# A change to a kernel

A Trainium2 kernel in Tile for eight cores. Each change is traced through the code before it is run; then its result is given, and at the end why.

## The inputs

From the reference program:

~~~python
kernel_name = 'mk_flamingo_gated_d1_seqx_r4_ee90e2'
~~~

The reference program's inputs, by name, type and shape, before any split over the cores:

~~~text
x: bfloat16 [4, 1024, 256]
ctx_1024: bfloat16 [4, 77, 256]
mask_BxSxS2_ff0: bfloat16 [4, 1024, 77]
g_xattn: bfloat16 [1]
g_ffn: bfloat16 [1]
L0_xattn_Wq: bfloat16 [256, 256]
L0_xattn_Wk: bfloat16 [256, 256]
L0_xattn_Wv: bfloat16 [256, 256]
L0_ffn_P_w: bfloat16 [64, 256]
L0_ffn_U1: bfloat16 [12, 64]
L0_ffn_U2: bfloat16 [12, 64]
L0_ffn_U3: bfloat16 [12, 64]
L0_ffn_W1: bfloat16 [12, 256, 256]
L0_ffn_W2: bfloat16 [12, 256, 256]
L0_ffn_b2: bfloat16 [12, 256]
~~~

## The kernel

This version passes the check below. Lines that stand in the diff are not repeated here, as marked.

~~~python
import concourse.bass as bass
import concourse.tile as tile
from concourse import mybir
from concourse.masks import make_identity
F32 = mybir.dt.float32
BF16 = mybir.dt.bfloat16
# ... lines 7 to 12 stand in the diff
    return {
        "x": (q, h, None),
        "ctx_1024": (q, None, None),
        "mask_BxSxS2_ff0": (q, h, None),
        "L0_ffn_W1": (q, h, None),
        "L0_ffn_W2": (q, h, None),
    }
def kernel(tc, ins, outs):
    nc = tc.nc
    out = outs[0]
    x, ctx, mask = ins["x"], ins["ctx_1024"], ins["mask_BxSxS2_ff0"]
    wq, wk, wv = ins["L0_xattn_Wq"], ins["L0_xattn_Wk"], ins["L0_xattn_Wv"]
# ... lines 25 to 316 stand in the diff
~~~

## The check

Each version is built for the chip and then run in the instruction-level simulator with its race detector on. The run must end, and the outputs must be finite and agree with the reference within bounds. A version can fail by a data race, a semaphore race, a deadlock, NaN or inf, wrong values, a read of memory that it has not written, or a refusal by the build. The simulator fills memory that was never written with NaN and refuses most reads of bytes that still belong to an earlier tile. Tile gives a tile its slot at its first write; tiles of one tag take their slots in the order in which the code first writes them, while other ready work may be reordered; a deadlock over slots is found when the kernel is built.

## Change 1, to the kernel above

~~~diff
--- before.py
+++ after.py
@@ -7,6 +7,7 @@
 ACT = mybir.ActivationFunctionType
 OP = mybir.AluOpType
 AX = mybir.AxisListType
+ENG = mybir.EngineType
 E, D, TT, NK = 12, 256, 4, 77
 def input_shard_spec():
     q, h = ("core_a", "core_b"), "hbm"
@@ -25,292 +26,400 @@
     pw, w1, w2, b2 = ins["L0_ffn_P_w"], ins["L0_ffn_W1"], ins["L0_ffn_W2"], ins["L0_ffn_b2"]
     us = [ins["L0_ffn_U3"], ins["L0_ffn_U1"], ins["L0_ffn_U2"]]
     with tc.sbuf_pool(name="const", bufs=1) as cp, tc.psum_pool(name="ps", bufs=1) as pp, \
-            tc.tile_pool(name="dram", bufs=1, space=bass.MemoryType.DRAM) as dp:
-        def tile_(shape, dt, name, **kw):
-            return cp.tile(shape, dt, name=name, **kw)
-        ident = tile_([128, 128], BF16, "ident")
+            tc.tile_pool(name="dram", bufs=1, space=bass.MemoryType.DRAM) as dp, \
+            tc.manual_schedule(engines={ENG.PE, ENG.DVE, ENG.Activation, ENG.Pool, ENG.SP}):
+        def T(shape, dt, name):
+            return cp.tile(shape, dt, name=name)
+        def bank(b, shape, dt, name):
+            return pp.tile(shape, dt, name=name, tag=f"b{b}", bufs=1)
+        V, A, P, G = nc.vector, nc.scalar, nc.tensor, nc.gpsimd
+        xv = x[0, :, :].rearrange("(p i) d -> p i d", i=TT)
+        x_sb = T([128, TT, D], BF16, "x_sb")
+        ctx_sb = T([NK, D], BF16, "ctx_sb")
+        wq_sb = T([128, 2, D], BF16, "wq_sb")
+        wk_sb = T([128, 2, D], BF16, "wk_sb")
+        wv_sb = T([128, 2, D], BF16, "wv_sb")
+        mask_sb = T([128, TT, NK], BF16, "mask_sb")
+        u_sb = T([3 * E, 64], BF16, "u_sb")
+        pw_sb = T([64, D], BF16, "pw_sb")
+        b2_sb = T([E, D], BF16, "b2_sb")
+        g_sb = T([128, 2], BF16, "g_sb")
+        w1_sb = T([128, 3, D], BF16, "w1_sb")
+        w2_sb = T([128, 3, D], BF16, "w2_sb")
+        nc.sync.dma_start(out=x_sb[:, 0:2, :], in_=xv[:, 0:2, :])
+        A.dma_start(out=wk_sb[:], in_=wk[:, :].rearrange("(a p) d -> p a d", p=128))
+        nc.sync.dma_start(out=wq_sb[:], in_=wq[:, :].rearrange("(a p) d -> p a d", p=128))
+        A.dma_start(out=ctx_sb[:], in_=ctx[0, :, :])
+        ident = T([128, 128], BF16, "ident")
         make_identity(nc, ident[:])
-        xv = x[0, :, :].rearrange("(p i) d -> p i d", i=TT)
-        mv_ = mask[0, :, :].rearrange("(p i) k -> p i k", i=TT)
-        x_sb = tile_([128, TT, D], BF16, "x_sb")
-        ctx_sb = tile_([NK, D], BF16, "ctx_sb")
-        wq_sb = tile_([128, 2, D], BF16, "wq_sb")
-        wk_sb = tile_([128, 2, D], BF16, "wk_sb")
-        wv_sb = tile_([128, 2, D], BF16, "wv_sb")
-        mask_sb = tile_([128, TT, NK], BF16, "mask_sb")
-        u_sb = tile_([3 * E, 64], BF16, "u_sb")
-        pw_sb = tile_([64, D], BF16, "pw_sb")
-        b2_sb = tile_([E, D], BF16, "b2_sb")
-        g_sb = tile_([128, 2], BF16, "g_sb")
-        w1_sb = tile_([128, 3, D], BF16, "w1_sb")
-        w2_sb = tile_([128, 3, D], BF16, "w2_sb")
-        nc.sync.dma_start(out=x_sb[:, 0:2, :], in_=xv[:, 0:2, :])
-        nc.scalar.dma_start(out=wk_sb[:], in_=wk[:, :].rearrange("(a p) d -> p a d", p=128))
-        nc.sync.dma_start(out=wq_sb[:], in_=wq[:, :].rearrange("(a p) d -> p a d", p=128))
-        nc.scalar.dma_start(out=ctx_sb[:], in_=ctx[0, :, :])
-        nc.gpsimd.dma_start(out=w1_sb[:], in_=w1[:, :, :].rearrange("e o d -> o e d"))
-        nc.scalar.dma_start(out=g_sb[:, 0:1], in_=ins["g_xattn"][0:1].partition_broadcast(128))
+        G.dma_start(out=w1_sb[:], in_=w1[:, :, :].rearrange("e o d -> o e d"))
+        A.dma_start(out=g_sb[:, 0:1], in_=ins["g_xattn"][0:1].partition_broadcast(128))
         nc.sync.dma_start(out=wv_sb[:], in_=wv[:, :].rearrange("(a p) d -> p a d", p=128))
-        nc.sync.dma_start(out=mask_sb[:], in_=mv_)
+        nc.sync.dma_start(out=mask_sb[:], in_=mask[0, :, :].rearrange("(p i) k -> p i k", i=TT))
         nc.sync.dma_start(out=x_sb[:, 2:4, :], in_=xv[:, 2:4, :])
-        nc.gpsimd.dma_start(out=w2_sb[:], in_=w2[:, :, :].rearrange("e o d -> o e d"))
+        G.dma_start(out=w2_sb[:], in_=w2[:, :, :].rearrange("e o d -> o e d"))
         for g in range(3):
-            nc.gpsimd.dma_start(out=u_sb[g * E:(g + 1) * E, :], in_=us[g][:, :])
-        nc.gpsimd.dma_start(out=pw_sb[:], in_=pw[:, :])
+            nc.sync.dma_start(out=u_sb[g * E:(g + 1) * E, :], in_=us[g][:, :])
+        nc.sync.dma_start(out=pw_sb[:], in_=pw[:, :])
         nc.sync.dma_start(out=g_sb[:, 1:2], in_=ins["g_ffn"][0:1].partition_broadcast(128))
         nc.sync.dma_start(out=b2_sb[:], in_=b2[:, :])
-        mhalf = tile_([128, 2], F32, "mhalf")
-        nc.vector.memset(mhalf[:], -0.5)
-        w1a = tile_([128, 8, 3 * D], BF16, "w1a")
-        w2a = tile_([128, 8, 3 * D], BF16, "w2a")
-        every = [tile_([128, 8, D], BF16, f"every{i}") for i in range(TT)]
-        def ps(shape, dt, name, tag, bufs):
-            return pp.tile(shape, dt, name=name, tag=tag, bufs=bufs)
+        mhalf = T([128, 2], F32, "mhalf")
+        V.memset(mhalf[:], -0.5)
+        w1a = T([128, 8, 3 * D], BF16, "w1a")
+        w2a = T([128, 8, 3 * D], BF16, "w2a")
+        every = [T([128, 8, D], BF16, f"every{i}") for i in range(TT)]
+        xc = T([128, TT, D], BF16, "xc")
+        xmean = T([128, TT, 2], F32, "xmean")
+        rs1 = T([128, TT], F32, "rs1")
+        xcT = T([128, TT, 2, 128], BF16, "xcT")
+        x1c = T([128, TT, D], BF16, "x1c")
+        m1 = T([128, TT], F32, "m1")
+        x1T = T([128, 2, TT, 128], BF16, "x1T")
+        cw = T([128, TT, 3, E], BF16, "cw")
+        cT = T([3 * E, TT, 128], BF16, "cT")
+        fac = T([128, TT, 3], F32, "fac")
+        ssq = T([128, TT], F32, "ssq")
+        st = T([128, TT, 6], F32, "st")
+        gt = T([128, 2], F32, "gt")
+        mq = T([128, 2, NK], BF16, "mq")
+        v_sb = T([NK, D + 1], BF16, "v_sb")
+        pu = T([128, 2, 3 * E], BF16, "pu")
+        sm = T([128, TT, NK], F32, "sm")
+        p = T([128, TT, NK], BF16, "p")
+        pT = T([NK, TT, 128], BF16, "pT")
+        nmx = T([128, TT], F32, "nmx")
+        ssum = T([128, TT], F32, "ssum")
+        rsum = T([128, TT], F32, "rsum")
+        sq = T([128, TT, D], BF16, "sq")
+        ve = T([128, TT], F32, "ve")
+        vf = T([128, TT], F32, "vf")
+        t8 = T([128, TT, 3, 8], F32, "t8")
+        zm = T([128, TT, 3, E], F32, "zm")
+        ez = T([128, TT, 3, E], F32, "ez")
+        sel = T([128, TT, 3, E], F32, "sel")
+        den = T([128, TT, 3], F32, "den")
+        live = {}
         with tc.collective(replica_groups=[list(range(8))], sems=2 + TT,
                            shared_outs=[w1a[:], w2a[:]] + [t[:] for t in every]) as cc:
             sems = cc.sems
-            xc = tile_([128, TT, D], BF16, "xc")
-            xmean = tile_([128, TT, 2], F32, "xmean")
-            rs1 = tile_([128, TT], F32, "rs1")
-            xcT = tile_([128, TT, 2, 128], BF16, "xcT")
-            def ln1(h):
+            def ln_stat(i):
+                V.bn_stats(st[:, i, :], x_sb[:, i, :])
+                V.bn_aggr(xmean[:, i, :], st[:, i, :])
+                V.tensor_scalar(xc[:, i, :], x_sb[:, i, :], xmean[:, i, 0:1], None, OP.subtract)
+            def ln_rs(h):
                 sl = slice(2 * h, 2 * h + 2)
+                G.tensor_scalar(ve[:, sl], xmean[:, sl, 1], 1e-5, None, OP.add)
+                G.tensor_tensor(rs1[:, sl], ve[:, sl], mhalf[:], OP.pow)
+            def ln_tr(i, b):
+                if i % 2 == 0:
+                    live["xcT"] = bank(b, [128, 2, 2, 128], BF16, "xcT_ps")
+                for k in range(2):
+                    P.transpose(live["xcT"][:, i % 2, k, :], xc[:, i, k * 128:(k + 1) * 128], ident[:])
+            def ln_evac(h, eng):
+                eng(xcT[:, 2 * h:2 * h + 2], live["xcT"][:])
+            def scores(h, b):
+                live["s"] = bank(b, [128, 2, NK], F32, "s_ps")
+                for j in range(2):
+                    for k in range(2):
+                        P.matmul(live["s"][:, j, :], lhsT=xcT[:, 2 * h + j, k, :], rhs=mq[:, k, :],
+                                 start=(k == 0), stop=(k == 1))
+            def smax(h):
+                for j in range(2):
+                    i = 2 * h + j
+                    V.scalar_tensor_tensor(sm[:, i, :], live["s"][:, j, :], rs1[:, i:i + 1], mask_sb[:, i, :],
+                                           OP.mult, OP.add)
+                V.tensor_reduce(nmx[:, 2 * h:2 * h + 2], sm[:, 2 * h:2 * h + 2, :], AX.X, OP.max, negate=True)
+            def sexp(i):
+                A.activation(p[:, i, :], sm[:, i, :], ACT.Exp, bias=nmx[:, i:i + 1], accum_out=ssum[:, i:i + 1])
+            def ptr(i, b):
+                if i % 2 == 0:
+                    live["pT"] = bank(b, [NK, 2, 128], BF16, "pT_ps")
+                P.transpose(live["pT"][:, i % 2, :], p[:, i, :], ident[:])
+            def ptevac(h, eng):
+                eng(pT[:, 2 * h:2 * h + 2, :], live["pT"][:])
+            def rs(h):
+                V.reciprocal(rsum[:, 2 * h:2 * h + 2], ssum[:, 2 * h:2 * h + 2])
+            def pv(i, b):
+                live["o", i] = bank(b, [128, D + 1], F32, "o_ps")
+                P.matmul(live["o", i][:], lhsT=pT[:, i, :], rhs=v_sb[:], start=True, stop=True)
+            def x1(i):
+                V.scalar_tensor_tensor(x1c[:, i, :], live["o", i][:, 0:D], rsum[:, i:i + 1], xc[:, i, :],
+                                       OP.mult, OP.add)
+            def mean1(i):
+                V.scalar_tensor_tensor(m1[:, i:i + 1], live["o", i][:, D:D + 1], rsum[:, i:i + 1],
+                                       xmean[:, i, 0:1], OP.mult, OP.add)
+            def square(i):
+                A.activation(sq[:, i, :], x1c[:, i, :], ACT.Square, accum_out=ssq[:, i:i + 1])
+            def rstd2(h):
+                sl = slice(2 * h, 2 * h + 2)
+                G.tensor_scalar(vf[:, sl], ssq[:, sl], 1.0 / D, 1e-5, OP.mult, OP.add)
+                G.tensor_tensor(fac[:, sl, 1], vf[:, sl], mhalf[:], OP.pow)
+            def x1tr(i, b):
+                if i % 2 == 0:
+                    live["x1T"] = bank(b, [128, 2, 2, 128], BF16, "x1T_ps")
+                for k in range(2):
+                    P.transpose(live["x1T"][:, k, i % 2, :], x1c[:, i, k * 128:(k + 1) * 128], ident[:])
+            def x1evac(h, eng):
+                eng(x1T[:, :, 2 * h:2 * h + 2, :], live["x1T"][:])
+            def zmm(h, b):
+                live["z"] = bank(b, [128, 2, 3, E], F32, "z_ps")
+                for j in range(2):
+                    for k in range(2):
+                        P.matmul(live["z"][:, j], lhsT=x1T[:, k, 2 * h + j, :], rhs=pu[:, k, :],
+                                 start=(k == 0), stop=(k == 1))
+            def top(h):
+                sl = slice(2 * h, 2 * h + 2)
+                z = live["z"]
+                for j in range(2):
+                    for g in range(3):
+                        V.max(t8[:, 2 * h + j, g, :], z[:, j, g, :])
+                V.tensor_tensor(zm[:, sl], z[:], t8[:, sl, :, 0:1].to_broadcast([128, 2, 3, E]), OP.subtract)
+                V.tensor_tensor(sel[:, sl], z[:], t8[:, sl, :, 2:3].to_broadcast([128, 2, 3, E]), OP.is_ge)
+            def rexp(h):
                 for i in range(2 * h, 2 * h + 2):
-                    st = tile_([128, 6], F32, f"st{i}")
-                    nc.vector.bn_stats(st[:], x_sb[:, i, :])
-                    nc.vector.bn_aggr(xmean[:, i, :], st[:])
-                    nc.vector.tensor_scalar(xc[:, i, :], x_sb[:, i, :], xmean[:, i, 0:1], None, OP.subtract)
-                ve = tile_([128, 2], F32, f"ve{h}")
-                nc.gpsimd.tensor_scalar(ve[:], xmean[:, sl, 1], 1e-5, None, OP.add)
-                nc.gpsimd.tensor_tensor(rs1[:, sl], ve[:], mhalf[:], OP.pow)
-                pt = ps([128, 2, 2, 128], BF16, "xcT_ps", "tr", 2)
-                for j in range(2):
-                    for k in range(2):
-                        nc.tensor.transpose(pt[:, j, k, :], xc[:, 2 * h + j, k * 128:(k + 1) * 128], ident[:])
-                nc.vector.tensor_copy(xcT[:, sl], pt[:])
-            ctxT = tile_([128, 2, NK + 1], BF16, "ctxT")
-            pt = ps([128, 2, NK + 1], BF16, "ctxT_ps", "tr", 2)
-            for k in range(2):
-                nc.tensor.transpose(pt[:, k, 0:NK], ctx_sb[:, k * 128:(k + 1) * 128], ident[0:NK, 0:NK])
-            nc.scalar.copy(ctxT[:, :, 0:NK], pt[:, :, 0:NK])
-            wk2 = ps([128, 2, D], F32, "wk2", "mm", 2)
-            for m in range(2):
-                for k in range(2):
-                    nc.tensor.matmul(wk2[:, m, :], lhsT=wk_sb[:, k, m * 128:(m + 1) * 128], rhs=wq_sb[:, k, :],
-                                     start=(k == 0), stop=(k == 1))
-            gt_w = tile_([128, 2, D], BF16, "gt_w")
-            nc.scalar.mul(gt_w[:], wk2[:], 1.0 / 16.0)
-            ln1(0)
-            mq_ps = ps([128, 2, NK], F32, "mq_ps", "mm", 2)
-            for m in range(2):
-                for k in range(2):
-                    nc.tensor.matmul(mq_ps[:, m, :], lhsT=gt_w[:, k, m * 128:(m + 1) * 128], rhs=ctxT[:, k, 0:NK],
-                                     start=(k == 0), stop=(k == 1))
-            mq = tile_([128, 2, NK], BF16, "mq")
-            nc.vector.tensor_copy(mq[:], mq_ps[:])
-            def wgather(src, dst, n, eng):
-                loc = tile_([128, 3, 2, 128], BF16, f"wloc{n}")
-                pt = ps([128, 3, 2, 128], BF16, f"wloc_ps{n}", "tr", 2)
+                    A.activation(ez[:, i], zm[:, i], ACT.Exp, scale=fac[:, i, 1:2])
+            def combine(h):
+                sl = slice(2 * h, 2 * h + 2)
+                V.tensor_tensor(sel[:, sl], sel[:, sl], ez[:, sl], OP.mult)
+                V.tensor_reduce(den[:, sl], sel[:, sl], AX.X, OP.add)
+                V.reciprocal(den[:, sl], den[:, sl])
+                V.tensor_tensor(den[:, sl], den[:, sl], fac[:, sl, :], OP.mult)
+                V.tensor_tensor(cw[:, sl], sel[:, sl], den[:, sl].unsqueeze(3).to_broadcast([128, 2, 3, E]), OP.mult)
+            def ctr(h, b):
+                live["cT"] = bank(b, [3 * E, 2, 128], BF16, "cT_ps")
+                for j in range(2):
+                    P.transpose(live["cT"][:, j, :], cw[:, 2 * h + j].rearrange("p g e -> p (g e)"), ident[:])
+            def ctevac(h, eng):
+                eng(cT[:, 2 * h:2 * h + 2, :], live["cT"][:])
+            def bounce_out(h, g):
+                cd = dp.tile([E, 256], BF16, name=f"cd{h}{g}")
+                nc.sync.dma_start(out=cd[:],
+                                  in_=cT[g * E:(g + 1) * E, 2 * h:2 * h + 2, :].rearrange("e i t -> e (i t)"))
+                return cd
+            def bounce_in(h, g, cd):
+                cb = T([128, E, 256], BF16, f"cb{h}{g}")
+                nc.sync.dma_start(out=cb[:], in_=cd[:].partition_broadcast(128))
+                return cb
+            def wtr(src, n, b):
+                live["w", n] = bank(b, [128, 3, 2, 128], BF16, f"wloc_ps{n}")
                 for e in range(3):
                     for k in range(2):
-                        nc.tensor.transpose(pt[:, e, k, :], src[:, e, k * 128:(k + 1) * 128], ident[:])
-                eng(loc[:], pt[:])
+                        P.transpose(live["w", n][:, e, k, :], src[:, e, k * 128:(k + 1) * 128], ident[:])
+            def wevac(n, dst, eng):
+                loc = T([128, 3, 2, 128], BF16, f"wloc{n}")
+                eng(loc[:], live["w", n][:])
                 inc = cc.remote_dma_broadcast_einops(dst[:], loc[:].rearrange("p e k o -> p (e k o)"),
                                                      remote_sem=sems[n], repeat="R p f -> S p R f")
                 cc.wait_inc(sems[n], inc, acquire=[dst[:]])
-            wgather(w1_sb, w1a, 0, nc.scalar.copy)
-            gt = tile_([128, 2], F32, "gt")
-            for g in range(2):
-                nc.scalar.activation(gt[:, g:g + 1], g_sb[:, g:g + 1], ACT.Tanh)
-            wvT = tile_([128, 2, D], BF16, "wvT")
-            pt = ps([128, 2, D], BF16, "wvT_ps", "tr", 2)
+            ln_stat(0)
+            ln_stat(1)
+            ln_rs(0)
+            ln_tr(0, 0)
+            ctxT = T([128, 2, NK + 1], BF16, "ctxT")
+            ct_ps = bank(6, [128, 2, NK + 1], BF16, "ctxT_ps")
+            for k in range(2):
+                P.transpose(ct_ps[:, k, 0:NK], ctx_sb[:, k * 128:(k + 1) * 128], ident[0:NK, 0:NK])
+            wk2 = bank(5, [128, 2, D], F32, "wk2")
+            for m in range(2):
+                for k in range(2):
+                    P.matmul(wk2[:, m, :], lhsT=wk_sb[:, k, m * 128:(m + 1) * 128], rhs=wq_sb[:, k, :],
+                             start=(k == 0), stop=(k == 1))
+            ln_tr(1, 0)
+            A.copy(ctxT[:, :, 0:NK], ct_ps[:, :, 0:NK])
+            gt_w = T([128, 2, D], BF16, "gt_w")
+            A.mul(gt_w[:, 0, :], wk2[:, 0, :], 1.0 / 16.0)
+            V.tensor_scalar(gt_w[:, 1, :], wk2[:, 1, :], 1.0 / 16.0, None, OP.mult)
+            wvT = T([128, 2, D], BF16, "wvT")
+            wv_ps = bank(7, [128, 2, D], BF16, "wvT_ps")
             for k in range(2):
                 for h in range(2):
-                    nc.tensor.transpose(pt[:, k, h * 128:(h + 1) * 128], wv_sb[:, h, k * 128:(k + 1) * 128], ident[:])
-            nc.scalar.copy(wvT[:], pt[:])
-            v_ps = ps([NK, D], F32, "v_ps", "mm", 2)
+                    P.transpose(wv_ps[:, k, h * 128:(h + 1) * 128], wv_sb[:, h, k * 128:(k + 1) * 128], ident[:])
+            mq_ps = bank(2, [128, 2, NK], F32, "mq_ps")
+            for m in range(2):
+                for k in range(2):
+                    P.matmul(mq_ps[:, m, :], lhsT=gt_w[:, k, m * 128:(m + 1) * 128], rhs=ctxT[:, k, 0:NK],
+                             start=(k == 0), stop=(k == 1))
+            ln_evac(0, V.tensor_copy)
+            V.tensor_copy(mq[:], mq_ps[:])
+            A.copy(wvT[:], wv_ps[:])
+            wtr(w1_sb, 0, 6)
+            scores(0, 1)
+            v_ps = bank(5, [NK, D], F32, "v_ps")
             for k in range(2):
-                nc.tensor.matmul(v_ps[:], lhsT=ctxT[:, k, 0:NK], rhs=wvT[:, k, :], start=(k == 0), stop=(k == 1))
-            vst = tile_([NK, 6], F32, "vst")
-            vmv = tile_([NK, 2], F32, "vmv")
-            nc.vector.bn_stats(vst[:], v_ps[:])
-            nc.vector.bn_aggr(vmv[:], vst[:])
-            v_sb = tile_([NK, D + 1], BF16, "v_sb")
-            nc.vector.tensor_scalar(v_sb[:, 0:D], v_ps[:], vmv[:, 0:1], gt[0:NK, 0:1], OP.subtract, OP.mult)
-            nc.vector.tensor_scalar(v_sb[:, D:D + 1], vmv[:, 0:1], gt[0:NK, 0:1], None, OP.mult)
-            x1c = tile_([128, TT, D], BF16, "x1c")
-            m1 = tile_([128, TT], F32, "m1")
-            x1T = tile_([128, 2, TT, 128], BF16, "x1T")
-            cw = tile_([128, TT, 3, E], BF16, "cw")
-            cT = tile_([3 * E, TT, 128], BF16, "cT")
-            fac = tile_([128, TT, 3], F32, "fac")
-            nc.vector.tensor_copy(fac[:], gt[:, 1:2].unsqueeze(2).to_broadcast([128, TT, 3]))
-            ssq = tile_([128, TT], F32, "ssq")
-            def attention(h):
-                sl = slice(2 * h, 2 * h + 2)
-                s_ps = ps([128, 2, NK], F32, "s_ps", "mm", 2)
-                sm = tile_([128, 2, NK], F32, f"sm{h}")
-                for j in range(2):
-                    for k in range(2):
-                        nc.tensor.matmul(s_ps[:, j, :], lhsT=xcT[:, 2 * h + j, k, :], rhs=mq[:, k, :],
-                                         start=(k == 0), stop=(k == 1))
-                for j in range(2):
-                    i = 2 * h + j
-                    nc.vector.scalar_tensor_tensor(sm[:, j, :], s_ps[:, j, :], rs1[:, i:i + 1], mask_sb[:, i, :],
-                                                   OP.mult, OP.add)
-                nmx = tile_([128, 2], F32, f"nmx{h}")
-                nc.vector.tensor_reduce(nmx[:], sm[:], AX.X, OP.max, negate=True)
-                p = tile_([128, 2, NK], BF16, f"p{h}")
-                ssum = tile_([128, 2], F32, f"ssum{h}")
-                for j in range(2):
-                    nc.scalar.activation(p[:, j, :], sm[:, j, :], ACT.Exp, bias=nmx[:, j:j + 1],
-                                         accum_out=ssum[:, j:j + 1])
-                rsum = tile_([128, 2], F32, f"rsum{h}")
-                nc.vector.reciprocal(rsum[:], ssum[:])
-                pt = ps([NK, 2, 128], BF16, "pT_ps", "tr", 2)
-                for j in range(2):
-                    nc.tensor.transpose(pt[:, j, :], p[:, j, :], ident[:])
-                pT = tile_([NK, 2, 128], BF16, f"pT{h}")
-                nc.vector.tensor_copy(pT[:], pt[:])
-                for j in range(2):
-                    i = 2 * h + j
-                    o_ps = ps([128, D + 1], F32, "o_ps", "mm", 2)
-                    nc.tensor.matmul(o_ps[:], lhsT=pT[:, j, :], rhs=v_sb[:], start=True, stop=True)
-                    nc.vector.scalar_tensor_tensor(x1c[:, i, :], o_ps[:, 0:D], rsum[:, j:j + 1], xc[:, i, :],
-                                                   OP.mult, OP.add)
-                    sq = tile_([128, D], BF16, "sq", bufs=2)
-                    nc.scalar.activation(sq[:], x1c[:, i, :], ACT.Square, accum_out=ssq[:, i:i + 1])
-                    nc.vector.scalar_tensor_tensor(m1[:, i:i + 1], o_ps[:, D:D + 1], rsum[:, j:j + 1],
-                                                   xmean[:, i, 0:1], OP.mult, OP.add)
-                ve = tile_([128, 2], F32, f"vf{h}")
-                nc.gpsimd.tensor_scalar(ve[:], ssq[:, sl], 1.0 / D, 1e-5, OP.mult, OP.add)
-                nc.gpsimd.tensor_tensor(fac[:, sl, 1], ve[:], mhalf[:], OP.pow)
-                pt = ps([128, 2, 2, 128], BF16, "x1T_ps", "tr", 2)
-                for j in range(2):
-                    for k in range(2):
-                        nc.tensor.transpose(pt[:, k, j, :], x1c[:, 2 * h + j, k * 128:(k + 1) * 128], ident[:])
-                nc.vector.tensor_copy(x1T[:, :, sl, :], pt[:])
-            def route(h):
-                sl = slice(2 * h, 2 * h + 2)
-                z = ps([128, 2, 3, E], F32, "z_ps", "mm", 2)
-                for j in range(2):
-                    for k in range(2):
-                        nc.tensor.matmul(z[:, j], lhsT=x1T[:, k, 2 * h + j, :], rhs=pu[:, k, :],
-                                         start=(k == 0), stop=(k == 1))
-                t8 = tile_([128, 2, 3, 8], F32, f"t8_{h}")
-                for j in range(2):
-                    for g in range(3):
-                        nc.vector.max(t8[:, j, g, :], z[:, j, g, :])
-                zm = tile_([128, 2, 3, E], F32, f"zm{h}")
-                nc.vector.tensor_tensor(zm[:], z[:], t8[:, :, :, 0:1].to_broadcast([128, 2, 3, E]), OP.subtract)
-                ez = tile_([128, 2, 3, E], F32, f"ez{h}")
-                for j in range(2):
-                    i = 2 * h + j
-                    nc.scalar.activation(ez[:, j], zm[:, j], ACT.Exp, scale=fac[:, i, 1:2])
-                sel = tile_([128, 2, 3, E], F32, f"sel{h}")
-                nc.vector.tensor_tensor(sel[:], z[:], t8[:, :, :, 2:3].to_broadcast([128, 2, 3, E]), OP.is_ge)
-                nc.vector.tensor_tensor(sel[:], sel[:], ez[:], OP.mult)
-                den = tile_([128, 2, 3], F32, f"den{h}")
-                nc.vector.tensor_reduce(den[:], sel[:], AX.X, OP.add)
-                nc.vector.reciprocal(den[:], den[:])
-                nc.vector.tensor_tensor(den[:], den[:], fac[:, sl, :], OP.mult)
-                nc.vector.tensor_tensor(cw[:, sl], sel[:], den[:].unsqueeze(3).to_broadcast([128, 2, 3, E]), OP.mult)
-                pt = ps([3 * E, 2, 128], BF16, "cT_ps", "tr", 2)
-                for j in range(2):
-                    nc.tensor.transpose(pt[:, j, :], cw[:, 2 * h + j].rearrange("p g e -> p (g e)"), ident[:])
-                nc.vector.tensor_copy(cT[:, sl, :], pt[:])
-            def bounce(h, g, n):
-                cd = dp.tile([E, 256], BF16, name=f"cd{h}{g}")
-                nc.sync.dma_start(out=cd[:], in_=cT[g * E:(g + 1) * E, 2 * h:2 * h + 2, :].rearrange("e i t -> e (i t)"))
-                cb = tile_([128, E, 256], BF16, f"cb{h}{g}")
-                nc.sync.dma_start(out=cb[:], in_=cd[:].partition_broadcast(128))
-                return cb
-            attention(0)
-            ln1(1)
-            uT = tile_([64, 3 * E], BF16, "uT")
-            pt = ps([64, 3 * E], BF16, "uT_ps", "tr", 2)
-            nc.tensor.transpose(pt[:], u_sb[:], ident[0:3 * E, 0:3 * E])
-            nc.scalar.copy(uT[:], pt[:])
-            pu_ps = ps([128, 2, 3 * E], F32, "pu_ps", "mm", 2)
+                P.matmul(v_ps[:], lhsT=ctxT[:, k, 0:NK], rhs=wvT[:, k, :], start=(k == 0), stop=(k == 1))
+            wevac(0, w1a, A.copy)
+            smax(0)
+            A.activation(gt[:, 0:1], g_sb[:, 0:1], ACT.Tanh)
+            sexp(0)
+            sexp(1)
+            vst = T([NK, 6], F32, "vst")
+            vmv = T([NK, 2], F32, "vmv")
+            V.bn_stats(vst[:], v_ps[:])
+            V.bn_aggr(vmv[:], vst[:])
+            V.tensor_scalar(v_sb[:, 0:D], v_ps[:], vmv[:, 0:1], gt[0:NK, 0:1], OP.subtract, OP.mult)
+            V.tensor_scalar(v_sb[:, D:D + 1], vmv[:, 0:1], gt[0:NK, 0:1], None, OP.mult)
+            wtr(w2_sb, 1, 7)
+            ptr(0, 0)
+            ptr(1, 0)
+            rs(0)
+            ptevac(0, V.tensor_copy)
+            pv(0, 1)
+            pv(1, 2)
+            ln_stat(2)
+            x1(0)
+            square(0)
+            x1(1)
+            square(1)
+            rstd2(0)
+            x1tr(0, 0)
+            uT = T([64, 3 * E], BF16, "uT")
+            u_ps = bank(6, [64, 3 * E], BF16, "uT_ps")
+            P.transpose(u_ps[:], u_sb[:], ident[0:3 * E, 0:3 * E])
+            x1tr(1, 0)
+            A.copy(uT[:], u_ps[:])
+            pu_ps = bank(5, [128, 2, 3 * E], F32, "pu_ps")
             for m in range(2):
-                nc.tensor.matmul(pu_ps[:, m, :], lhsT=pw_sb[:, m * 128:(m + 1) * 128], rhs=uT[:], start=True, stop=True)
-            pu = tile_([128, 2, 3 * E], BF16, "pu")
-            nc.scalar.copy(pu[:], pu_ps[:])
-            route(0)
-            cb0 = tile_([128, E, 256], BF16, "cb0")
-            for e in range(0, E, 2):
-                cps = ps([128, 2, 2, 128], F32, "cb_ps", "cb", 2)
+                P.matmul(pu_ps[:, m, :], lhsT=pw_sb[:, m * 128:(m + 1) * 128], rhs=uT[:], start=True, stop=True)
+            A.copy(pu[:], pu_ps[:])
+            mean1(0)
+            mean1(1)
+            x1evac(0, V.tensor_copy)
+            ln_stat(3)
+            ln_rs(1)
+            ln_tr(2, 3)
+            zmm(0, 1)
+            ln_tr(3, 3)
+            wevac(1, w2a, A.copy)
+            A.activation(gt[:, 1:2], g_sb[:, 1:2], ACT.Tanh)
+            V.tensor_copy(fac[:, :, 0:3:2], gt[:, 1:2].unsqueeze(2).to_broadcast([128, TT, 2]))
+            top(0)
+            rexp(0)
+            ln_evac(1, A.copy)
+            combine(0)
+            xs_all = T([128, E, 2, 256], BF16, "xs_all")
+            hT = T([128, 2, TT, 128], BF16, "hT")
+            hs_all = T([128, 2, E, 256], BF16, "hs_all")
+            yo = T([128, TT, D], BF16, "yo")
+            cb0 = T([128, E, 256], BF16, "cb0")
+            def cbroad(q, b):
+                e = 2 * q
+                cps = bank(b, [128, 2, 2, 128], F32, "cb_ps")
                 for ee in range(2):
                     for j in range(2):
-                        nc.tensor.matmul(cps[:, ee, j, :],
-                                         lhsT=cw[:, j, 1, e + ee:e + ee + 1].to_broadcast([128, 128]),
-                                         rhs=ident[:], start=True, stop=True)
-                nc.scalar.copy(cb0[:, e:e + 2, :], cps[:].rearrange("p a j t -> p a (j t)"))
-            cb2a = bounce(0, 2, 0)
-            wgather(w2_sb, w2a, 1, nc.scalar.copy)
-            attention(1)
-            route(1)
-            cb1b = bounce(1, 1, 1)
-            cb2b = bounce(1, 2, 2)
-            hT = tile_([128, 2, TT, 128], BF16, "hT")
-            xs_all = tile_([128, E, 2, 256], BF16, "xs_all")
-            def ffn1(h, cb):
-                xt = x1T[:, :, 2 * h:2 * h + 2, :].rearrange("p k i t -> p k (i t)")
+                        P.matmul(cps[:, ee, j, :], lhsT=cw[:, j, 1, e + ee:e + ee + 1].to_broadcast([128, 128]),
+                                 rhs=ident[:], start=True, stop=True)
+                A.copy(cb0[:, e:e + 2, :], cps[:].rearrange("p a j t -> p a (j t)"))
+            def xs(h, e, cb):
+                V.tensor_tensor(xs_all[:, e], x1T[:, :, 2 * h:2 * h + 2, :].rearrange("p k i t -> p k (i t)"),
+                                cb[:, e, :].unsqueeze(1).to_broadcast([128, 2, 256]), OP.mult)
+            def hs(h, k, e, cb):
+                ht = hT[:, k, 2 * h:2 * h + 2, :].rearrange("p i t -> p (i t)")
+                V.tensor_tensor(hs_all[:, k, e:e + 2, :], cb[:, e:e + 2, :],
+                                ht.unsqueeze(1).to_broadcast([128, 2, 256]), OP.mult)
+            def mm1(e, m):
+                for k in range(2):
+                    c0 = (2 * (e % 3) + k) * 128
+                    P.matmul(live["hp"][:, m, :], lhsT=w1a[:, 2 * (e // 3) + m, c0:c0 + 128],
+                             rhs=xs_all[:, e, k, :], start=(e == 0 and k == 0 and m == 0),
+                             stop=(e == E - 1 and k == 1), skip_group_check=True)
+            def gelu(h, m):
+                A.activation(hT[:, m, 2 * h:2 * h + 2, :].rearrange("p i t -> p (i t)"), live["hp"][:, m, :], ACT.Gelu)
+            def mm2(e, k, j):
+                q = e // 3
+                c0 = (2 * (e % 3) + k) * 128
+                P.matmul(live["y"][:, j, :], lhsT=hs_all[:, k, e, j * 128:(j + 1) * 128],
+                         rhs=w2a[:, 2 * q:2 * q + 2, c0:c0 + 128], start=False,
+                         stop=(e == E - 1 and k == 1), skip_group_check=True)
+            def yinit(h):
+                live["y"] = bank(7, [128, 2, D], F32, "y")
+                for j in range(2):
+                    i = 2 * h + j
+                    P.matmul(live["y"][:, j, :], lhsT=cT[0:E, i, :], rhs=b2_sb[:], start=(j == 0), stop=False,
+                             skip_group_check=True)
+                    for k in range(2):
+                        P.matmul(live["y"][:, j, k * 128:(k + 1) * 128], lhsT=x1T[:, k, i, :], rhs=ident[:],
+                                 start=False, stop=False, skip_group_check=True)
+            def finish(h, j):
+                i = 2 * h + j
+                V.tensor_scalar(yo[:, i, :], live["y"][:, j, :], m1[:, i:i + 1], None, OP.add)
+                inc = cc.remote_dma_broadcast_einops(every[i][:], yo[:, i, :], remote_sem=sems[2 + i],
+                                                     repeat="R p f -> S p R f")
+                cc.wait_inc(sems[2 + i], inc, acquire=[every[i][:]])
+                nc.sync.dma_start(
+                    out=out.rearrange("b (h p i) d -> p (b h) i d", h=2, p=128)[:, :, i, :], in_=every[i][:])
+            cds = {}
+            def b_bounce():
+                cds[1] = bounce_out(1, 1)
+                cds[2] = bounce_out(1, 2)
+                cds["cb1"] = bounce_in(1, 1, cds[1])
+                cds["cb2"] = bounce_in(1, 2, cds[2])
+            def a_bounce():
+                cds["a2"] = bounce_in(0, 2, bounce_out(0, 2))
+            steps = [
+                lambda: (ctr(0, 0), ctevac(0, V.tensor_copy), a_bounce(), scores(1, 4)),
+                lambda: (smax(1), sexp(2), sexp(3)),
+                lambda: (ptr(2, 3), ptr(3, 3), ptevac(1, A.copy), rs(1)),
+                lambda: (pv(2, 4), pv(3, 5), x1(2), square(2)),
+                lambda: (x1(3), square(3), x1tr(2, 3), rstd2(1)),
+                lambda: (x1tr(3, 3), x1evac(1, A.copy), mean1(2), mean1(3)),
+                lambda: zmm(1, 4),
+                lambda: (top(1), rexp(1)),
+                lambda: combine(1),
+                lambda: (ctr(1, 3), ctevac(1, V.tensor_copy), b_bounce()),
+            ]
+            live["hp"] = bank(6, [128, 2, 256], F32, "hp")
+            cbroad(0, 1)
+            cbroad(1, 2)
+            for e in range(E):
+                xs(0, e, cb0)
+                if e < E // 2:
+                    mm1(e, 0)
+                    mm1(e, 1)
+                else:
+                    mm1(e, 0)
+                if e % 2 == 0 and e // 2 + 2 < E // 2:
+                    cbroad(e // 2 + 2, 1 + (e // 2) % 2)
+                if steps:
+                    steps.pop(0)()
+            gelu(0, 0)
+            for e in range(E // 2, E):
+                mm1(e, 1)
+            yinit(0)
+            gelu(0, 1)
+            for e in range(0, E, 2):
+                hs(0, 0, e, cds["a2"])
+            for j in range(2):
                 for e in range(E):
-                    nc.vector.tensor_tensor(xs_all[:, e], xt, cb[:, e, :].unsqueeze(1).to_broadcast([128, 2, 256]),
-                                            OP.mult)
-                hp = ps([128, 2, 256], F32, "hp", "hp", 1)
-                def mm(e, k, m):
-                    nc.tensor.matmul(hp[:, m, :],
-                                     lhsT=w1a[:, 2 * (e // 3) + m, (2 * (e % 3) + k) * 128:(2 * (e % 3) + k + 1) * 128],
-                                     rhs=xs_all[:, e, k, :], start=(e == 0 and k == 0 and m == 0),
-                                     stop=(e == E - 1 and k == 1), skip_group_check=True)
-                for e in range(E // 2):
-                    for m in range(2):
-                        for k in range(2):
-                            mm(e, k, m)
-                for m in range(2):
-                    for e in range(E // 2, E):
-                        for k in range(2):
-                            mm(e, k, m)
-                    nc.scalar.activation(hT[:, m, 2 * h:2 * h + 2, :].rearrange("p i t -> p (i t)"), hp[:, m, :],
-                                         ACT.Gelu)
-            hs_all = tile_([128, 2, E, 256], BF16, "hs_all")
-            yo = tile_([128, TT, D], BF16, "yo")
-            def ffn2(h, cb):
-                for k in range(2):
-                    ht = hT[:, k, 2 * h:2 * h + 2, :].rearrange("p i t -> p (i t)")
-                    for e in range(0, E, 2):
-                        nc.vector.tensor_tensor(hs_all[:, k, e:e + 2, :], cb[:, e:e + 2, :],
-                                                ht.unsqueeze(1).to_broadcast([128, 2, 256]), OP.mult)
-                y = ps([128, 2, D], F32, "y", "y", 1)
-                for j in range(2):
-                    i = 2 * h + j
-                    nc.tensor.matmul(y[:, j, :], lhsT=cT[0:E, i, :], rhs=b2_sb[:], start=(j == 0), stop=False,
-                                     skip_group_check=True)
-                    for k in range(2):
-                        nc.tensor.matmul(y[:, j, k * 128:(k + 1) * 128], lhsT=x1T[:, k, i, :], rhs=ident[:],
-                                         start=False, stop=False, skip_group_check=True)
-                def mm(e, k, j):
-                    q = e // 3
-                    c0 = (2 * (e % 3) + k) * 128
-                    nc.tensor.matmul(y[:, j, :], lhsT=hs_all[:, k, e, j * 128:(j + 1) * 128],
-                                     rhs=w2a[:, 2 * q:2 * q + 2, c0:c0 + 128], start=False,
-                                     stop=(e == E - 1 and k == 1), skip_group_check=True)
-                for j in range(2):
-                    for e in range(E):
-                        mm(e, 0, j)
-                for j in range(2):
-                    i = 2 * h + j
-                    for e in range(E):
-                        mm(e, 1, j)
-                    nc.vector.tensor_scalar(yo[:, i, :], y[:, j, :], m1[:, i:i + 1], None, OP.add)
-                    inc = cc.remote_dma_broadcast_einops(every[i][:], yo[:, i, :], remote_sem=sems[2 + i],
-                                                         repeat="R p f -> S p R f")
-                    cc.wait_inc(sems[2 + i], inc, acquire=[every[i][:]])
-                    nc.sync.dma_start(
-                        out=out.rearrange("b (h p i) d -> p (b h) i d", h=2, p=128)[:, :, i, :], in_=every[i][:])
-            ffn1(0, cb0)
-            ffn2(0, cb2a)
-            ffn1(1, cb1b)
-            ffn2(1, cb2b)
+                    mm2(e, 0, j)
+            for e in range(0, E, 2):
+                hs(0, 1, e, cds["a2"])
+            for e in range(E):
+                mm2(e, 1, 0)
+            finish(0, 0)
+            for e in range(E):
+                mm2(e, 1, 1)
+            for e in range(E):
+                xs(1, e, cds["cb1"])
+                if e == 1:
+                    finish(0, 1)
+            live["hp"] = bank(6, [128, 2, 256], F32, "hp")
+            for e in range(E // 2):
+                mm1(e, 0)
+                mm1(e, 1)
+            for e in range(E // 2, E):
+                mm1(e, 0)
+            gelu(1, 0)
+            for e in range(E // 2, E):
+                mm1(e, 1)
+            yinit(1)
+            gelu(1, 1)
+            for k in range(2):
+                for e in range(0, E, 2):
+                    hs(1, k, e, cds["cb2"])
+            for j in range(2):
+                for e in range(E):
+                    mm2(e, 0, j)
+            for j in range(2):
+                for e in range(E):
+                    mm2(e, 1, j)
+                finish(1, j)
~~~

### Trace

1. The hunks in order:
   - `ENG` is added.
   - The `with` line gains `tc.manual_schedule(engines={...})` over five engines, so each engine runs in the order written.
   - `bank(b, ...)` replaces the tags tr/mm/cb/hp/y by `b0` to `b7`, each with `bufs=1`.
   - The `u_sb` and `pw_sb` loads move from `nc.gpsimd` to `nc.sync`, and `make_identity` follows the first loads.
   - Per-half tiles (`sm`, `p`, `pT`, `nmx`, `ssum`, `rsum`, `ve`, `vf`, `t8`, `zm`, `ez`, `sel`, `den`) and the per-`i` tiles `st` become slices of one tile.
   - The functions are split into small steps and interleaved, with PSUM tiles held in `live`.
   - `gt_w` is written half by ScalarE and half by VectorE, and `fac` only in columns 0 and 2.
   - A `steps` list of ten lambdas is popped inside the first xs/mm1 loop; the two halves of the FFN are written out.
   - `b_bounce` issues both DRAM writes before both reads.

2. PSUM space. There are eight tags of one bank each. The largest tiles are `wk2` [128,2,256] F32 = 2048 bytes, `cps` 2*2*128*4 = 2048, `hp` 2048 and `y` 2048. `wloc_ps` is 3*2*128*2 = 1536 and `o_ps` 257*4 = 1028. Each fits the 2 KiB bank that the Trainium skill's PSUM page gives, and eight banks are exactly filled.

3. Does some tile of a bank have a reader written after the next tile's first write? With one slot and fixed engine order, that could be a deadlock.
   - b0: `xcT_ps` ends at `ln_evac(0, V.tensor_copy)`, then `ptr(0, 0)`. `ptevac(0, ...)` precedes `x1tr(0, 0)`, and `x1evac(0, ...)` precedes `ctr(0, 0)`.
   - b1: `scores(0, 1)` is read by `smax(0)` before `pv(0, 1)`. That tile is read by `x1(0)` and `mean1(0)`, both before `zmm(0, 1)`. `top(0)` precedes `cbroad(0, 1)`.
   - b2: `mq_ps` is copied before `pv(1, 2)`, and `mean1(1)` precedes `cbroad(1, 2)`.

4. The remaining banks:
   - b3: `ln_tr(2, 3)`, `ln_tr(3, 3)`, then `ln_evac(1, A.copy)` before the loop. `ptr(2, 3)` and `ptevac(1)` share step index 2; `x1tr(2, 3)` is index 4; `x1evac(1)` index 5; `ctr(1, 3)` index 9.
   - b4: `scores(1, 4)` index 0, `smax(1)` index 1, `pv(2, 4)` index 3, `x1(2)` index 3, `mean1(2)` index 5, `zmm(1, 4)` index 6, `top(1)` index 7.
   - b5: `wk2` is scaled before `v_ps`; `v_sb` is computed before `pu_ps`; `A.copy(pu[:], ...)` precedes `pv(3, 5)`, whose last reader is `mean1(3)`.
   - b6: `ct_ps`, `wloc_ps0`, `u_ps`, `hp`, each copied before the next. The second `hp` follows `gelu(0, 1)`.
   - b7: `wv_ps`, `wloc_ps1`, `y`. `yinit(1)` follows `finish(0, 1)`, called at `e == 1` of the second xs loop.

   No bank has a reader behind its successor's first write.

5. Is a `live` entry replaced while the old one is still wanted? `live["xcT"]` is replaced at `ln_tr(2, 3)`, after `ln_evac(0)`; `live["s"]` after `smax(0)`; `live["pT"]` after `ptevac(0)`; `live["z"]` after `top(0)`. `live["hp"]` is replaced after both gelus of half 0. `live["y"]` is replaced only in `yinit(1)`, after `finish(0, 1)`. Every name resolves to the intended tile.

6. The first FFN loop. Before it, `cbroad(0, 1)` and `cbroad(1, 2)` fill cb0 experts 0 to 3. At e=0, `cbroad(2, 1)` fills 4 and 5; e=2 gives `cbroad(3, 2)`; e=4 `cbroad(4, 1)`; e=6 `cbroad(5, 2)` fills 10 and 11; at e=8 the test 4+2 < 6 is false. `xs(0, 4, cb0)` comes after e=0 and `xs(0, 10, cb0)` after e=6, so every slice of cb0 is written first. Ten steps are popped in trips 0 to 9, so `cds["a2"]`, `cds["cb1"]` and `cds["cb2"]` exist before `hs(0, 0, ...)` and `xs(1, ...)`.

7. Accumulation bits. For `hp`, the only start is e=0, k=0, m=0, issued first in its bank. The m=1 columns then find clear bits and overwrite, as the skill's PSUM page describes. Experts 0 to 5 run both m, 6 to 11 run m=0, then m=1 for 6 to 11 follows: each (e, m) exactly once. `y` starts at j=0 only, on disjoint columns for j=1. `scores` and `zmm` complete one j's pair of matmuls before starting the next. None loses a partial sum.

8. PSUM bank conflicts. `A.mul(gt_w[:, 0, :], wk2[:, 0, :], ...)` and `V.tensor_scalar(gt_w[:, 1, :], wk2[:, 1, :], ...)` read one bank from two engines, and the skill's PSUM page counts read against read as a collision. Does anything order them? Both use one PSUM tile, and Tile serializes any same-bank pair of two engines within a tensor. The schedule fixes order on each engine; the dependencies and semaphores remain. The same tracker covers `gelu(0, 0)` against `mm1(e, 1)` and `finish(0, 0)` against `mm2(e, 1, 1)`. No unordered pair is visible.

9. `fac`. `rstd2(0)` writes `fac[:, 0:2, 1]`, then `V.tensor_copy(fac[:, :, 0:3:2], ...)` writes columns 0 and 2 from [128,4,2]. Could the later copy destroy the rstd? The step of 2 skips column 1. `rexp(0)` reads column 1 and `combine(0)` all three, after both writes. `rstd2(1)` writes [2:4, 1] at index 4, before `rexp(1)` at index 7. `gt` column 1 is written just before its copy, and column 0 before `v_sb`.

10. Other first reads. `ln_rs(1)` follows `ln_stat(3)`, so `rs1[:, 2:4]` exists for `smax(1)`. `mean1(2)` and `x1(2)` use `rsum` from `rs(1)` at index 2. `x1(2)` uses `xc` from `ln_stat(2)`. `pu` is copied before `zmm(0, 1)`. `ctxT_ps` writes 77 of 78 columns and reads 77; the odd transpose's pad falls in column 77, unread. VectorE instructions on PSUM have one PSUM tensor each, and Pool's `G.tensor_scalar` and `G.tensor_tensor` touch only `xmean`, `ve`, `rs1`, `ssq`, `vf`, `fac` and `mhalf` in SBUF.

11. DRAM tiles. `b_bounce` writes `cd11` and `cd12` before reading `cd11`. Were they SBUF tiles that shared one slot, SP would wait on its own later read. Does the name decide the slot? In the passing kernel all SBUF tiles come from the single `return cp.tile(shape, dt, name=name, **kw)`, all but `sq` with `bufs=1`, and most live together, so distinct names must have distinct slots. `cd11` and `cd12` are distinct; the suspicion closes.

12. Collectives. `sems[0]`, `sems[1]` and `sems[2 + i]` each serve one broadcast and one `cc.wait_inc`. All cores broadcast before waiting, in the same order, so a wait blocking an in-order queue does not hold back its own broadcast. On SP, both bounces precede the output DMAs that wait for `every[i]`. No cycle appears.

13. SBUF. The large tiles are `w1a`, `w2a`, `xs_all`, `hs_all` at 12288 each, `every` 16384 and four cb tiles at 6144: about 90 KB. The rest adds some tens of KB, far below 208 KiB.

14. Weighing: no fault was found. The riskiest accesses are the one-slot banks under fixed order, closed for b7 by `if e == 1: finish(0, 1)` before `yinit(1)` and for b4 by `mean1(2)` at index 5 before `zmm(1, 4)`. Residual doubt lies in how the manual schedule treats the collective's own instructions. The forecast is a pass.

Verdict before the run: it passes the check (chance of passing: 79 in 100).

### Result

The version passed the check.

## Why change 1 passed

A near version read memory that it had not written, or went out of bounds:

~~~text
concourse.bass_interp.WorkerFailure: Worker process crashed during simulation: 2 (exit code 1)
Worker 2 raised RuntimeError: Attempt to read data for sbuf tensor xmean_146 (id: 27) accessed memory that's partially uninitialized
~~~

From that version to this one:

~~~diff
--- before.py
+++ after.py
@@ -267,5 +267,4 @@
             pv(1, 2)
             ln_stat(2)
-            ln_rs(1)
             x1(0)
             square(0)
@@ -287,4 +286,5 @@
             x1evac(0, V.tensor_copy)
             ln_stat(3)
+            ln_rs(1)
             ln_tr(2, 3)
             zmm(0, 1)
~~~

The order that the near version broke is that of `ln_rs(1)` against `ln_stat(3)`. Its first instruction, `G.tensor_scalar(ve[:, sl], xmean[:, sl, 1], 1e-5, None, OP.add)`, has `sl` = 2:4, so it reads `xmean` for tiles 2 and 3 at once. The only writer of tile 3 is `V.bn_aggr(xmean[:, i, :], st[:, i, :])` inside `ln_stat(3)`. In this version `ln_stat(3)` is followed by `ln_rs(1)`, so both columns are written in program order before the Pool read, and Tile turns that into a wait of Pool on VectorE.

The near version called `ln_rs(1)` straight after `ln_stat(2)`, with `ln_stat(3)` further down. In straight code, a dependency that Tile itself adds for a read can only point to a write already traced, so the read of tile 3 had no writer to wait for. The message fits: `xmean_146`, "partially uninitialized", since tile 2 was written and tile 3 was not. The rule, that a read must follow its write in the traced order, comes from the code and the message.

The move still leaves `rs1[:, 2:4]` ready for its consumer, `smax(1)`, which runs at index 1 of `steps`.

On a chip. No chip run of this version is shown, and a pass in the simulator leaves that open.

The trace in hindsight. Step 10 decided it: "`ln_rs(1)` follows `ln_stat(3)`" is the very order the near version lacked, though the final step ranked the PSUM banks as riskier. Step 12 is false in its "a wait blocking an in-order queue": `cc.wait_inc` by default executes nothing and holds no engine; later accesses to the `acquire` buffers wait. Its finding of no cycle stands. Step 11 leaned on the unprinted naming rule of the pools; the pass shows no deadlock from its two DRAM tiles, and it settles for the simulator the closing doubt about the collective under the manual schedule. Step 13's rough space sum is also settled by the build.

To carry over. When a fixed-order rewrite splits a routine into per-tile and per-pair steps, check that each pair-wide read, such as `xmean[:, sl, 1]`, is written after the calls that fill both of its tiles.
